# A change to a kernel

A Trainium2 kernel in raw Bass. Each change is traced through the code before it is run; then its result is given, and at the end why.

## The inputs

From the reference program:

~~~python
kernel_name = 'mk_xattn_ffn_d1_seqx_r4_c09d8c'
~~~

The reference program's inputs, by name, type and shape:

~~~text
x: float32 [8, 100, 256]
ctx_1024: float32 [8, 361, 256]
L0_ffn_ln1_g: float32 [256]
L0_ffn_ln1_b: float32 [256]
L0_ffn_attn_w: float32 [256, 256]
L0_ffn_ln2_g: float32 [256]
L0_ffn_ln2_b: float32 [256]
L0_ffn_gate_w: float32 [8, 256]
L0_ffn_gate_proj: float32 [8, 1024, 256]
L0_ffn_up_proj: float32 [8, 1024, 256]
L0_ffn_down_proj: float32 [8, 256, 1024]
~~~

## The kernel

This version passes the check below. Parts that the changes do not touch are left out, as marked.

~~~python
from contextlib import ExitStack
import concourse.bass as bass
from concourse import mybir
F32 = mybir.dt.float32
BF16 = mybir.dt.bfloat16
U32 = mybir.dt.uint32
I32 = mybir.dt.int32
ALU = mybir.AluOpType
ACT = mybir.ActivationFunctionType
AX_X = mybir.AxisListType.X
NB = 8
J = 100
NI = 361
H = 256
HC = H // 128
F = 1024
FC = F // 128
NE = 8
BR = 25
KB = 16
NK = -(-NI // BR)
CB = 4
CR = CB * BR
NC = -(-NI // CR)
ROWS = [min(CR, NI - c * CR) for c in range(NC)]
BLOCKS = [min(CB, NK - c * CB) for c in range(NC)]
W = J + NK - 1
END_K, END_R = (NI - 1) // BR, (NI - 1) % BR
GC = 3
G = 4
PG = NB // 2
LAG = [0, 1, 2, 3, 4]
BIG = 1e30
EPS = 1e-5
RING = 3
TOP = 2
ST = 128
NT = (TOP * NB * J + NE * (ST - 1)) // ST
MT = -(-NB * J // ST)
EW = 3 * HC * F
def align_and_route(nc, x, ctx_t, ctx_n, ln, attn_t, gate_t, gate_proj, up_proj, down_proj, out):
    with ExitStack() as stack:
        def sb(name, shape, dt=F32):
            return stack.enter_context(nc.sbuf_tensor(name, shape, dt))
        def sem(name):
            return stack.enter_context(nc.semaphore(name))
        bank = [stack.enter_context(nc.psum_tensor(f"bank{i}", [128, 512], F32)) for i in range(8)]
        rows_out = nc.dram_tensor("distance_rows", (NK * BR, NB, J), F32, kind="Internal").ap()
        rows_back = nc.dram_tensor("path_rows", (NK * BR, NB, J), F32, kind="Internal").ap()
        normed = nc.dram_tensor("normed_rows", (NB * J, H), F32, kind="Internal").ap()
        weights = sb("weights", [128, RING, EW])
        big = sb("big", [128, BR, W])
        cost = sb("cost", [128, W + 1, BR + 1])
        shared = sb("shared", [128, W * (BR + 1) * 2])
        trail = sb("trail", [128, W, 2 * BR + 1], BF16)
        stage = sb("stage", [128, NC, NB, J])
        ctxn = sb("ctxn", [128, NC, NB, H])
        xs = sb("xs", [128, NB, H])
        xn = sb("xn", [128, NB, H])
        xT = sb("xT", [128, HC, NB, J])
        attn_w = sb("attn_w", [128, HC, H])
        gate_w = sb("gate_w", [128, HC, NE])
        ln_w = sb("ln_w", [128, 4, HC])
        ident = sb("ident", [128, 128])
        quarter = sb("quarter", [128, CR])
        seed = sb("seed", [128, 2 * BR], BF16)
        first = sb("first", [128, 2])
        bn6 = sb("bn6", [128, 3, NB, 6])
        mv = sb("mv", [128, 3, NB, 2])
        std = sb("std", [128, 3, NB])
        rstd = sb("rstd", [128, 3, NB])
        shift = sb("shift", [128, 3, NB])
        aa = sb("aa", [128, NC, NB])
        eps = sb("eps", [128, 1])
        best = sb("best", [128, 2, BR])
        step_in = sb("step_in", [128, 2, 2 * BR], BF16)
        top = sb("top", [128, NB, 8])
        topi = sb("topi", [128, NB, 8], U32)
        tops = sb("tops", [128, NB, 2])
        iota_e = sb("iota_e", [128, NE])
        picked = sb("picked", [128, TOP, NB, NE])
        chosen = sb("chosen", [128, NB, NE], BF16)
        before = sb("before", [128, ST], BF16)
        ones = sb("ones", [128, 128], BF16)
        count = sb("count", [128, NE])
        steps = sb("steps", [128, MT])
        more = sb("more", [128, NE, MT])
        tiles = sb("tiles", [128, NE])
        zero8 = sb("zero8", [128, NE])
        ends = sb("ends", [128, NE])
        base = sb("base", [128, NE])
        place = sb("place", [128, NB, NE])
        hit = sb("hit", [128, TOP, NB, NE])
        placef = sb("placef", [128, TOP, NB])
        slot = sb("slot", [128, TOP, NB], U32)
        inner = sb("inner", [128, TOP, NB], U32)
        outer = sb("outer", [128, TOP, NB])
        tile_no = sb("tile_no", [128, NT])
        passed = sb("passed", [128, NT, NE])
        tile_e = sb("tile_e", [128, NT])
        wrap = sb("wrap", [128, 2, NT])
        tile_w = sb("tile_w", [128, NT])
        table = sb("table", [1, 2, NT], I32)
        ends_i = sb("ends_i", [1, NE], I32)
        row_no = sb("row_no", [128, ST])
        tile_first = sb("tile_first", [128, NT])
        batch_at = sb("batch_at", [128, NB])
        row_at = sb("row_at", [128, 1])
        w_rest = sb("w_rest", [128, NB, TOP])
        w_part = sb("w_part", [128, 3, NB, TOP], BF16)
        part = sb("part", [128, 5, NT])
        behind = sb("behind", [128, 1])
        slot_w = sb("slot_w", [128, NT])
        slot_t = sb("slot_t", [128, NT])
        empty = sb("empty", [128, NT])
        fetch = sb("fetch", [128, NT], U32)
        target = sb("target", [128, NT], U32)
        flat = cost[:, :, :].rearrange("p s r -> p (s r)")
        act_g = flat[:, 0:1024].rearrange("p (q f) -> p q f", q=2)
        hid = flat[:, 1024:2048].rearrange("p (q f) -> p q f", q=2)
        row_in = flat[:, 2048:2560].rearrange("p (q h) -> p q h", q=2)
        flat = big[:, :, :].rearrange("p r w -> p (r w)")
        hidT = flat[:, 0:1024].rearrange("p (q f s) -> p q f s", q=2, f=4)
        tT = flat[:, 1024:1536].rearrange("p (q c s) -> p q c s", q=2, c=HC)
        scaled = flat[:, 1536:2048].rearrange("p (q h) -> p q h", q=2)
        ctxT = [shared[:, HC * NB * c * CR:HC * NB * (c * CR + ROWS[c])].rearrange("p (k b r) -> p k b r", k=HC, b=NB)
                for c in range(NC)]
        sq = cost[:, :, :].rearrange("p s r -> p (s r)")[:, 2048:2048 + H]
        xsq = cost[:, :, :].rearrange("p s r -> p (s r)")[:, BR + 1:BR + 1 + HC * NB * J].rearrange(
            "p (c b j) -> p c b j", c=HC, b=NB)
        least = xn[:, :, :].rearrange("p b h -> p (b h)")[:, 1024:1024 + 2 * GC * BR].rearrange(
            "p (q s r) -> p q s r", q=2, s=GC)
        bb = xn[0:CR, :, :].rearrange("p b h -> p (b h)")[:, 0:NB * J].rearrange("p (h n) -> p h n", h=2)
        half = shared[:, :].bitcast(BF16)
        NA = W * (BR + 1) * 2
        ups = half[:, 0:NA].rearrange("p (s r t) -> p s r t", s=W, t=2)
        goes = half[:, NA:2 * NA].rearrange("p (s r t) -> p s r t", s=W, t=2)
        spare = ctxn[:, :, :, :].rearrange("p c b h -> p (c b h)")
        zs = spare[:, 0:NB * H].rearrange("p (b h) -> p b h", b=NB)
        hs = spare[:, NB * H:2 * NB * H].rearrange("p (b h) -> p b h", b=NB)
        n = TOP * NB
        match = half[:, 0:n * ST].rearrange("p (n s) -> p n s", n=n)
        marks = half[:, n * ST:n * (ST + 5 * NT)].rearrange("p (n k t) -> p n k t", n=n, k=5)
        in_tile = half[:, n * (ST + 5 * NT):n * (ST + 6 * NT)].rearrange("p (n t) -> p n t", n=n)
        wflat = weights[:, :, :].rearrange("p r n -> p (r n)")
        s_x = sem("x_loaded")
        s_ct = [sem(f"ctx_t_loaded{c}") for c in range(NC)]
        s_cn = [sem(f"ctx_n_loaded{c}") for c in range(NC)]
        s_small = sem("small_loaded")
        s_w = [sem(f"expert_loaded{i}") for i in range(RING)]
        s_pool = sem("constants_ready")
        s_v = sem("vector_step")
        s_var = sem("variances_ready")
        s_std = sem("std_ready")
        s_norm = sem("normed_ready")
        s_tr = sem("transposed")
        s_trc = sem("transposed_copied")
        s_xsq = sem("squares_of_x")
        s_bb = sem("column_norms_ready")
        s_aa = sem("row_norms_ready")
        s_dot = sem("products_ready")
        s_sqd = sem("squares_ready")
        s_dist = sem("distances_ready")
        s_skew = [sem(f"distances_skewed{c}") for c in range(NC)]
        s_rows = [sem(f"distance_rows_stored{c}") for c in range(NC)]
        s_prow = [sem(f"path_rows_stored{c}") for c in range(NC)]
        s_back = sem("path_steps")
        s_path = sem("path_copied")
        s_unskew = [sem(f"path_staged{c}") for c in range(NC)]
        s_exp = sem("expanded")
        s_x2 = sem("residual_added")
        s_mv = [sem(f"variances{n}") for n in range(3)]
        s_dev = [sem(f"deviations{n}") for n in range(3)]
        s_scale = [None, sem("scales1"), sem("scales2")]
        s_y = sem("second_norm")
        s_z = sem("third_norm")
        s_zt = sem("third_norm_turned")
        s_ztc = sem("third_norm_copied")
        s_att = sem("attn_ready")
        s_h = sem("h_ready")
        s_t = sem("t_ready")
        s_tt = sem("t_turned")
        s_ttc = sem("t_copied")
        s_log = sem("logits_ready")
        s_sum = sem("x_plus_h_ready")
        s_dif = sem("gate_difference")
        s_sig = sem("gate_weights")
        s_gu = sem("gate_up_ready")
        s_silu = sem("silu_ready")
        s_hid = sem("hidden_ready")
        s_ht = sem("hidden_turned")
        s_htc = sem("hidden_copied")
        s_down = sem("down_ready")
        s_o = sem("tile_scaled")
        s_in = sem("tile_inputs_ready")
        s_in_t = sem("tile_inputs_turned")
        s_ready = sem("experts_ready")
        s_rank = sem("ranks_ready")
        s_pick = sem("choices_for_ranks")
        s_match = sem("slots_matched")
        s_heavy = sem("weights_marked")
        s_marks = sem("slots_filled")
        s_index = sem("slot_tokens_ready")
        s_saved = sem("normed_rows_stored")
        s_table = sem("tables_ready")
        s_row = [sem(f"tile_rows_loaded{p}") for p in range(2)]
        s_init = sem("output_started")
        s_added = sem("tile_added")
        block = stack.enter_context(nc.Block())
        POOL_FIRST = 4
        POOL_EARLY = 7
        POOL_ALL = POOL_EARLY + 15
        assert W % GC == 0 and GC == 3
        COPIES = [(76, W), (44, 76), (12, 44), (8, 12), (4, 8), (0, 4)]
        D_BANK = [4, 5, 6, 7, 2, 3]
        @block.sync
        def _(sp):
            sp.dma_start(xs[0:J, :, :], x).then_inc(s_x, 16)
            for c in range(NC):
                n, o = ROWS[c], HC * NB * c * CR
                sp.dma_start(shared[:, o:o + HC * NB * n], ctx_t[:, o:o + HC * NB * n]).then_inc(s_ct[c], 16)
                sp.dma_start(ctxn[0:n, c, :, :], ctx_n[c * CR:c * CR + n, :, :]).then_inc(s_cn[c], 16)
            sp.dma_start(attn_w[:, :, :], attn_t).then_inc(s_small, 16)
            sp.dma_start(gate_w[:, :, :], gate_t).then_inc(s_small, 16)
            sp.dma_start(ln_w[:, :, :], ln).then_inc(s_small, 16)
            sp.wait_ge(s_pool, POOL_EARLY)
            for c in range(NC):
                sp.wait_ge(s_rows[c], 16)
                for k in range(c * CB, c * CB + BLOCKS[c]):
                    sp.dma_start(big[k:128:KB, :, k:k + J],
                                 rows_out[k * BR:(k + 1) * BR, :, :].rearrange("r b j -> b r j")
                                 ).then_inc(s_skew[c], 16)
            def load_expert(e):
                r = weights[:, e % RING, :]
                n = HC * F
                sp.dma_start(r[:, 0:n], gate_proj[e]).then_inc(s_w[e % RING], 16)
                sp.dma_start(r[:, n:2 * n], up_proj[e]).then_inc(s_w[e % RING], 16)
                sp.dma_start(r[:, 2 * n:3 * n], down_proj[e]).then_inc(s_w[e % RING], 16)
            for e in range(RING):
                load_expert(e)
            for n, c in enumerate(reversed(range(NC))):
                sp.wait_ge(s_path, len(COPIES) - NC + 1 + n)
                for k in range(c * CB, c * CB + BLOCKS[c]):
                    sp.dma_start(rows_back[k * BR:(k + 1) * BR, :, :].rearrange("r b j -> b r j"),
                                 big[k:128:KB, :, k:k + J]).then_inc(s_prow[c], 16)
            for e in range(RING):
                sp.wait_ge(s_w[e], 48)
                sp.sem_inc(s_ready, 1)
            sp.wait_ge(s_t, PG)
            sp.dma_start(normed.rearrange("(b j) h -> j b h", b=NB), zs[0:J, :, :]).then_inc(s_saved, 16)
            sp.wait_ge(s_sum, PG)
            sp.dma_start(out[0:NB * J, :].rearrange("(b j) h -> j b h", b=NB), xs[0:J, :, :]).then_inc(s_init, 16)
            sp.wait_ge(s_table, 1)
            for e in range(RING, NE):
                last_tile = sp.value_load(ends_i[0:1, e - RING:e - RING + 1], min_val=0, max_val=NT)
                sp.wait_ge(s_down, last_tile * 2 + 1)
                load_expert(e)
                sp.wait_ge(s_w[e % RING], 48 * (e // RING + 1))
                sp.sem_inc(s_ready, 1)
        @block.gpsimd
        def _(pool):
            pool.memset(ident[:, :], 0.0).then_inc(s_pool, 1)
            pool.memset(eps[:, :], EPS).then_inc(s_pool, 1)
            pool.wait_ge(s_pool, 2)
            pool.affine_select(out=ident[:, :], in_=ident[:, :], compare_op=ALU.not_equal, fill=1.0,
                               base=0, pattern=[[-1, 128]], channel_multiplier=1).then_inc(s_pool, 1)
            pool.memset(quarter[:, :], 0.25).then_inc(s_pool, 1)
            pool.memset(stage[:, NC - 1, :, :], 0.0).then_inc(s_pool, 1)
            pool.memset(big[:, :, :], BIG).then_inc(s_pool, 1)
            pool.memset(cost[:, 0, :], BIG).then_inc(s_pool, 1)
            pool.iota(iota_e[:, :], pattern=[[1, NE]], base=0, channel_multiplier=0,
                      allow_small_or_imprecise_dtypes=True).then_inc(s_pool, 1)
            pool.iota(steps[:, :], pattern=[[ST, MT]], base=0, channel_multiplier=0,
                      allow_small_or_imprecise_dtypes=True).then_inc(s_pool, 1)
            pool.iota(tile_no[:, :], pattern=[[1, NT]], base=0, channel_multiplier=0,
                      allow_small_or_imprecise_dtypes=True).then_inc(s_pool, 1)
            pool.memset(zero8[:, :], 0.0).then_inc(s_pool, 1)
            pool.memset(ones[:, :], 1.0).then_inc(s_pool, 1)
            pool.memset(before[:, :], 1.0).then_inc(s_pool, 1)
            pool.iota(row_no[:, :], pattern=[[1, ST]], base=0, channel_multiplier=0,
                      allow_small_or_imprecise_dtypes=True).then_inc(s_pool, 1)
            pool.iota(tile_first[:, :], pattern=[[ST, NT]], base=0, channel_multiplier=0,
                      allow_small_or_imprecise_dtypes=True).then_inc(s_pool, 1)
            pool.iota(batch_at[:, :], pattern=[[J, NB]], base=0, channel_multiplier=0,
                      allow_small_or_imprecise_dtypes=True).then_inc(s_pool, 1)
            pool.iota(row_at[:, :], pattern=[[0, 1]], base=1, channel_multiplier=1,
                      allow_small_or_imprecise_dtypes=True).then_inc(s_pool, 1)
            pool.iota(behind[:, :], pattern=[[0, 1]], base=NB * J + 1, channel_multiplier=1,
                      allow_small_or_imprecise_dtypes=True).then_inc(s_pool, 1)
            pool.wait_ge(s_pool, POOL_EARLY + 11)
            pool.affine_select(out=before[:, :], in_=before[:, :], compare_op=ALU.is_gt, fill=0.0,
                               base=0, pattern=[[1, ST]], channel_multiplier=-1).then_inc(s_pool, 1)
            for c in range(NC):
                pool.wait_ge(s_dist, 2 * c + 2)
                nr = BLOCKS[c] * BR
                pool.dma_start(rows_out[c * CR:c * CR + nr, :, :], stage[0:nr, c, :, :]).then_inc(s_rows[c], 16)
            pool.wait_ge(s_dot, 2 * NC)
            pool.memset(ups[:, :, :, 1], 1.0).then_inc(s_pool, 1)
            pool.memset(ups[:, W - 1, 0, 0:1], 0.0).then_inc(s_pool, 1)
            pool.memset(goes[:, W - 1, 0, 0:1], 0.0).then_inc(s_pool, 1)
            for g in range(PG):
                pool.wait_ge(s_h, g + 1)
                pool.tensor_tensor(xs[0:J, 2 * g:2 * g + 2, :], xs[0:J, 2 * g:2 * g + 2, :],
                                   hs[0:J, 2 * g:2 * g + 2, :], ALU.add).then_inc(s_sum, 1)
            def fetch_rows(t):
                if t >= 2:
                    pool.wait_ge(s_in_t, t - 1)
                pool.indirect_dma_start(row_in[:, t % 2, :], None, normed[:, :],
                                        bass.IndirectOffsetOnAxis(ap=fetch[:, t:t + 1], axis=0)
                                        ).then_inc(s_row[t % 2], 16)
            pool.wait_ge(s_saved, 16)
            pool.wait_ge(s_index, 1)
            for t in range(4):
                fetch_rows(t)
            pool.wait_ge(s_init, 16)
            pool.wait_ge(s_index, 2)
            for t in range(NT):
                if t + 4 < NT:
                    fetch_rows(t + 4)
                pool.wait_ge(s_o, t + 1)
                if t:
                    pool.wait_ge(s_added, 16 * t)
                pool.indirect_dma_start(out[:, :], bass.IndirectOffsetOnAxis(ap=target[:, t:t + 1], axis=0),
                                        scaled[:, t % 2, :], None, compute_op=ALU.add).then_inc(s_added, 16)
            pool.wait_ge(s_added, 16 * NT)
        @block.scalar
        def _(act):
            act.wait_ge(s_var, 1)
            act.wait_ge(s_pool, POOL_FIRST)
            nc.scalar.activation(std[0:J, 0, :], mv[0:J, 0, :, 1], ACT.Sqrt, bias=eps[0:J, :]).then_inc(s_std, 1)
            for h in range(2):
                for c in range(HC):
                    act.wait_ge(s_tr, HC * h + c + 1)
                    nc.scalar.activation(xT[:, c, G * h:G * h + G, :],
                                         bank[2 * c + h][:, 0:G * J].rearrange("p (b j) -> p b j", b=G),
                                         ACT.Copy, scale=-2.0).then_inc(s_trc, 1)
            def row_norms(c):
                act.wait_ge(s_cn[c], 16)
                for b in range(NB):
                    if c + b:
                        act.wait_ge(s_aa, c * NB + b)
                    nc.scalar.activation(sq[0:ROWS[c], :], ctxn[0:ROWS[c], c, b, :], ACT.Square,
                                         accum_out=aa[0:ROWS[c], c, b:b + 1]).then_inc(s_aa, 1)
            row_norms(0)
            for c in range(NC):
                if c + 1 < NC - 1:
                    row_norms(c + 1)
                for h in range(2):
                    act.wait_ge(s_sqd, 2 * c + h + 1)
                    v = stage[0:ROWS[c], c, G * h:G * h + G, :]
                    nc.scalar.activation(v, v, ACT.Sqrt).then_inc(s_dist, 1)
            def stage_path(c):
                act.wait_ge(s_prow[c], 16 * BLOCKS[c])
                nr = BLOCKS[c] * BR
                act.dma_start(stage[0:nr, c, :, :], rows_back[c * CR:c * CR + nr, :, :]).then_inc(s_unskew[c], 16)
            for s0, s1 in COPIES:
                if s0 == 0:
                    stage_path(NC - 1)
                act.wait_ge(s_back, W - s0)
                nc.scalar.activation(big[:, :, s0:s1].rearrange("p r w -> p w r"),
                                     trail[:, s0:s1, 2:2 * BR + 1:2][:, :, ::-1],
                                     ACT.Copy).then_inc(s_path, 1)
            for c in reversed(range(NC - 1)):
                stage_path(c)
            def deviation(n, g):
                act.wait_ge(s_mv[n], g + 1)
                nc.scalar.activation(std[0:J, n, 2 * g:2 * g + 2], mv[0:J, n, 2 * g:2 * g + 2, 1],
                                     ACT.Sqrt, bias=eps[0:J, :]).then_inc(s_dev[n], 1)
            def norm(n, g, src, ready):
                act.wait_ge(s_scale[n], g + 1)
                for b in (2 * g, 2 * g + 1):
                    last = nc.scalar.activation(zs[0:J, b, :], src[0:J, b, :], ACT.Identity,
                                                scale=rstd[0:J, n, b:b + 1], bias=shift[0:J, n, b:b + 1])
                last.then_inc(ready, 1)
            def copy_turned(g, first_bank, gain, turned, copied):
                act.wait_ge(turned, g + 1)
                for c in range(HC):
                    last = nc.scalar.activation(xT[:, c, 2 * g:2 * g + 2, :],
                                                bank[first_bank + g % 2][:, 2 * c * J:2 * (c + 1) * J].rearrange(
                                                    "p (b j) -> p b j", b=2),
                                                ACT.Identity, scale=ln_w[:, gain, c:c + 1],
                                                bias=ln_w[:, gain + 1, c:c + 1])
                last.then_inc(copied, 1)
            act.wait_ge(s_small, 48)
            for turn in range(1, PG + 4):
                g1, g2, g3 = turn - 1, turn - 2, turn - 4
                if g1 < PG:
                    deviation(0, g1)
                if 0 <= g2 < PG:
                    deviation(1, g2)
                if 0 <= g3 < PG:
                    deviation(2, g3)
                if 0 <= g2 < PG:
                    if g2 == 0:
                        act.wait_ge(s_exp, PG)
                    norm(1, g2, xn, s_z)
                if 0 <= g3 < PG:
                    act.wait_ge(s_zt, g3 + 1)
                    norm(2, g3, hs, s_t)
                if 0 <= g2 < PG:
                    copy_turned(g2, 0, 0, s_zt, s_ztc)
                if 0 <= g3 < PG:
                    act.wait_ge(s_att, g3 + 1)
                    copy_turned(g3, 2, 2, s_tt, s_ttc)
            act.wait_ge(s_dif, 1)
            nc.scalar.activation(tops[0:J, :, :], tops[0:J, :, :], ACT.Sigmoid).then_inc(s_sig, 1)
            def silu(n, q):
                act.wait_ge(s_gu, n + 1)
                if not isinstance(n, int) or n >= 2:
                    act.wait_ge(s_hid, n - 1)
                nc.scalar.activation(act_g[:, q, :], bank[q][:, :], ACT.Silu).then_inc(s_silu, 1)
            def copy_hidden(n, q):
                act.wait_ge(s_ht, n + 1)
                if not isinstance(n, int) or n >= 2:
                    act.wait_ge(s_down, n)
                nc.scalar.activation(hidT[:, q, :, :], bank[4 + q][:, :].rearrange("p (f j) -> p f j", f=4),
                                     ACT.Copy).then_inc(s_htc, 1)
            def tile(t, p):
                silu(2 * t + 1, 1)
                copy_hidden(2 * t, 0)
                silu(2 * t + 2, 0)
                copy_hidden(2 * t + 1, 1)
            silu(0, 0)
            tile(0, 0)
            with act.Fori(0, (NT - 2) // 2) as i:
                tile(2 * i + 1, 1)
                tile(2 * i + 2, 0)
            silu(2 * NT - 1, 1)
            copy_hidden(2 * NT - 2, 0)
            copy_hidden(2 * NT - 1, 1)
        @block.vector
        def _(dve):
            done = [0]
            def link(ins):
                done[0] += 1
                ins.then_inc(s_v, 1)
                dve.wait_ge(s_v, done[0])
            dve.wait_ge(s_x, 16)
            for b in range(NB):
                last = nc.vector.bn_stats(out=bn6[0:J, 0, b, :], in_=xs[0:J, b, :])
            link(last)
            for b in range(NB):
                last = nc.vector.bn_aggr(out=mv[0:J, 0, b, :], in_=bn6[0:J, 0, b, :])
            last.then_inc(s_var, 1)
            dve.wait_ge(s_std, 1)
            dve.wait_ge(s_var, 1)
            link(nc.vector.reciprocal(rstd[0:J, 0, :], std[0:J, 0, :]))
            for b in range(NB):
                nc.vector.tensor_scalar(xn[0:J, b, :], xs[0:J, b, :], mv[0:J, 0, b, 0:1], rstd[0:J, 0, b:b + 1],
                                        ALU.subtract, ALU.mult).then_inc(s_norm, 1)
            for h in range(2):
                for c in range(HC):
                    dve.wait_ge(s_trc, HC * h + c + 1)
                    v = xT[:, c, G * h:G * h + G, :]
                    nc.vector.tensor_tensor(xsq[:, c, G * h:G * h + G, :], v, v, ALU.mult).then_inc(s_xsq, 1)
            dve.wait_ge(s_pool, POOL_EARLY)
            nc.vector.memset(seed[:, :], 0.0)
            nc.vector.tensor_reduce(first[:, 0:1], ident[:, 0:128:KB], AX_X, ALU.add)
            link(nc.vector.tensor_reduce(first[:, 1:2], ident[:, END_K:128:KB], AX_X, ALU.add))
            nc.vector.tensor_scalar(cost[:, 0, 0:1], first[:, 0:1], -BIG, BIG, ALU.mult, ALU.add)
            at = 2 * (BR - 1 - END_R) + 1
            link(nc.vector.tensor_copy(seed[:, at:at + 1], first[:, 1:2]))
            for n in range(2 * NC):
                c, h = n // 2, n % 2
                if n == 2 * NC - 4:
                    r = ROWS[NC - 1]
                    dve.wait_ge(s_cn[NC - 1], 16)
                    for b in range(NB):
                        last = nc.vector.scalar_tensor_tensor(weights[0:r, RING - 1, b * H:(b + 1) * H],
                                                              ctxn[0:r, NC - 1, b, :], 1.0, ctxn[0:r, NC - 1, b, :],
                                                              ALU.mult, ALU.mult, accum_out=aa[0:r, NC - 1, b:b + 1])
                    link(last)
                dve.wait_ge(s_dot, n + 1)
                if c == 0:
                    dve.wait_ge(s_bb, h + 1)
                    link(nc.vector.tensor_copy(bb[:, h, :], bank[h][0:CR, 0:G * J]))
                if c < NC - 1:
                    dve.wait_ge(s_aa, NB * (c + 1))
                for b in range(G * h, G * h + G):
                    o = slice((b % G) * J, (b % G + 1) * J)
                    last = nc.vector.scalar_tensor_tensor(stage[0:ROWS[c], c, b, :], bank[D_BANK[n % 6]][0:ROWS[c], o],
                                                          aa[0:ROWS[c], c, b:b + 1], bb[0:ROWS[c], h, o],
                                                          ALU.add, ALU.add)
                link(last)
                v = stage[0:ROWS[c], c, G * h:G * h + G, :]
                nc.vector.tensor_scalar(v, v, 0.0, None, ALU.max).then_inc(s_sqd, 1)
            def choice(s, stage_of):
                up_c = cost[:, s + 1:s + 1 + GC, 0:BR]
                dg_c, lf_c = cost[:, s:s + GC, 0:BR], cost[:, s:s + GC, 1:BR + 1]
                up_o = ups[:, s:s + GC, BR:0:-1, 0]
                dg_o, lf_o = goes[:, s:s + GC, BR:0:-1, 0], goes[:, s:s + GC, BR - 1::-1, 1]
                low = least[:, s // GC % 2, :, :]
                ins = [(low, up_c, lf_c, ALU.min), (up_o, up_c, lf_c, ALU.is_le), (dg_o, dg_c, low, ALU.is_le),
                       (up_o, dg_o, up_o, ALU.is_lt), (lf_o, dg_o, up_o, ALU.is_equal)][stage_of]
                nc.vector.tensor_tensor(*ins).then_inc(s_v, 1)
                done[0] += 1
                return done[0]
# ... lines 498 to 522 left out
            for k in range(5):
                made[k] = choice(W - GC, k)
                dve.wait_ge(s_v, made[k])
            dve.wait_ge(s_pool, POOL_ALL)
            down = [(p & 16) | min((p & 15) + 1, 15) for p in range(32)]
            for m in (ups, goes):
# ... lines 529 to 545 left out
            def two(a, g):
                return a[0:J, 2 * g:2 * g + 2, :]
            def pair(i):
                return bank[i][0:J, :].rearrange("p (b h) -> p b h", b=2)
# ... lines 550 to 617 left out
            link(nc.vector.tensor_tensor(more[:, :, :], count[:, :].unsqueeze(2).to_broadcast([128, NE, MT]),
                                         steps[:, :].unsqueeze(1).to_broadcast([128, NE, MT]), ALU.is_gt))
            link(nc.vector.tensor_reduce(tiles[:, :], more[:, :, :], AX_X, ALU.add))
            link(nc.vector.tensor_tensor_scan(ends[:, :], tiles[:, :], zero8[:, :], 0.0, ALU.add, ALU.add))
# ... lines 622 to 676 left out
            def inputs(t, p):
                dve.wait_ge(s_in_t, t + 1)
                if not isinstance(t, int) or t >= 2:
                    dve.wait_ge(s_gu, 2 * t - 2)
                for c in range(HC):
                    last = nc.vector.tensor_scalar(tT[:, p, c, :], bank[7][:, c * ST:(c + 1) * ST],
                                                   ln_w[:, 2, c:c + 1], ln_w[:, 3, c:c + 1], ALU.mult, ALU.add)
                last.then_inc(s_in, 1)
            def hidden(n, q):
                dve.wait_ge(s_silu, n + 1)
                if not isinstance(n, int) or n >= 2:
                    dve.wait_ge(s_ht, n - 1)
                nc.vector.tensor_tensor(hid[:, q, :], act_g[:, q, :], bank[2 + q][:, :], ALU.mult).then_inc(s_hid, 1)
            def scale(t, p):
                dve.wait_ge(s_down, 2 * t + 3)
                if not isinstance(t, int) or t >= 2:
                    dve.wait_ge(s_added, 16 * (t - 1))
                nc.vector.tensor_scalar(scaled[:, p, :], bank[6][:, 0:H], slot_w[:, bass.ds(t, 1)], None,
                                        ALU.mult).then_inc(s_o, 1)
# ... lines 696 to 700 left out
            def tile(t, p):
                inputs(t + 1, 1 - p)
                hidden(2 * t + 1, 1)
                scale(t - 1, 1 - p)
                hidden(2 * t + 2, 0)
# ... lines 706 to 714 left out
        def _(pe):
            pe.wait_ge(s_pool, POOL_FIRST)
            for h in range(2):
                for c in range(HC):
# ... lines 719 to 743 left out
            def keep_awake(n):
                for _ in range(n):
                    nc.tensor.matmul(bank[3][:, 0:256], ident[:, :], attn_w[:, 0, :], start=True, stop=True)
# ... lines 747 to 756 left out
            def turn_pair(g, first_bank, ready, turned, copied):
                pe.wait_ge(ready, g + 1)
                if g >= 2:
                    pe.wait_ge(copied, g - 1)
                for c in range(HC):
                    for b in range(2):
                        o = (2 * c + b) * J
                        last = nc.tensor.transpose(bank[first_bank + g % 2][:, o:o + J],
                                                   zs[0:J, 2 * g + b, c * 128:(c + 1) * 128], ident[0:J, 0:J])
                last.then_inc(turned, 1)
# ... lines 767 to 819 left out
            def expert(t):
                return pe.value_load(table[0:1, 0, bass.ds(t, 1)], min_val=0, max_val=NE - 1)
            def place_of(t):
                return pe.value_load(table[0:1, 1, bass.ds(t, 1)], min_val=0, max_val=(RING - 1) * EW)
            def turn_in(t, p, loads):
                pe.wait_ge(s_row[p], 16 * loads)
                if not isinstance(t, int) or t >= 1:
                    pe.wait_ge(s_in, t)
                for c in range(HC):
                    last = nc.tensor.transpose(bank[7][:, c * ST:(c + 1) * ST],
                                               row_in[:, p, c * 128:(c + 1) * 128],
                                               ident[:, :])
                last.then_inc(s_in_t, 1)
            def gate_up(n, q, p, at):
                if not isinstance(n, int) or n >= 2:
                    pe.wait_ge(s_hid, n - 1)
                for k in range(2):
                    for c in range(HC):
                        nc_o = (k * HC + c) * F + q * 512
                        last = nc.tensor.matmul(bank[2 * k + q][:, :], tT[:, p, c, :], wflat[:, bass.ds(at + nc_o, 512)],
                                                start=(c == 0), stop=(c == HC - 1))
                last.then_inc(s_gu, 1)
            def first_half(t, p):
                e, at = expert(t), place_of(t)
                pe.wait_ge(s_ready, e + 1)
                pe.wait_ge(s_in, t + 1)
                gate_up(2 * t, 0, p, at)
            def turn_hidden(n, q):
                pe.wait_ge(s_hid, n + 1)
                if not isinstance(n, int) or n >= 2:
                    pe.wait_ge(s_htc, n - 1)
                for f in range(4):
                    last = nc.tensor.transpose(bank[4 + q][:, f * ST:(f + 1) * ST], hid[:, q, f * 128:(f + 1) * 128],
                                               ident[:, :])
                last.then_inc(s_ht, 1)
            def down(n, q, t, p, at):
                pe.wait_ge(s_htc, n + 1)
                if q == 0 and (not isinstance(t, int) or t >= 1):
                    pe.wait_ge(s_o, t)
                for f in range(4):
                    o = 2 * HC * F + (4 * q + f) * H
                    last = nc.tensor.matmul(bank[6][:, 0:H], hidT[:, q, f, :],
                                            wflat[:, bass.ds(at + o, H)], start=(q == 0 and f == 0), stop=(q == 1 and f == 3))
                last.then_inc(s_down, 1)
# ... lines 864 to 922 left out
def kernel(x, ctx_1024, L0_ffn_ln1_g, L0_ffn_ln1_b, L0_ffn_attn_w, L0_ffn_ln2_g, L0_ffn_ln2_b,
# ... lines 924 to 927 left out
    def by_partition(a, axis):
        a = np.moveaxis(np.asarray(a), axis, 0)
        return np.moveaxis(a.reshape((a.shape[0] // 128, 128) + a.shape[1:]), 0, 1)
# ... lines 931 to 945 left out
    for name, a in laid.items():
        arrays[name] = np.ascontiguousarray(a)
        args.append(nc.dram_tensor(name, a.shape, mybir.dt.from_np(a.dtype), kind="ExternalInput").ap())
    args.append(nc.dram_tensor("out", (NB * J + ST, H), F32, kind="ExternalOutput").ap())
# ... lines 950 to 953 left out
~~~

## The check

Each version is built for the chip and then run in the instruction-level simulator with its race detector on. The run must end, and the outputs must be finite and agree with the reference within bounds. A version can fail by a data race, a semaphore race, a deadlock, NaN or inf, wrong values, a read of memory that it has not written, or a refusal by the build. The simulator fills memory that was never written with NaN and refuses most reads of bytes that still belong to an earlier tile.

## Change 1, to the kernel above

~~~diff
--- before.py
+++ after.py
@@ -209,7 +209,7 @@
         block = stack.enter_context(nc.Block())
         POOL_FIRST = 4
         POOL_EARLY = 7
-        POOL_ALL = POOL_EARLY + 15
+        POOL_ALL = POOL_EARLY + 16
         assert W % GC == 0 and GC == 3
         COPIES = [(76, W), (44, 76), (12, 44), (8, 12), (4, 8), (0, 4)]
         D_BANK = [4, 5, 6, 7, 2, 3]
@@ -279,6 +279,8 @@
             pool.memset(before[:, :], 1.0).then_inc(s_pool, 1)
             pool.iota(row_no[:, :], pattern=[[1, ST]], base=0, channel_multiplier=0,
                       allow_small_or_imprecise_dtypes=True).then_inc(s_pool, 1)
+            pool.wait_ge(s_pool, POOL_EARLY + 2)
+            pool.memset(steps[:, 0:1], -1.0).then_inc(s_pool, 1)
             pool.iota(tile_first[:, :], pattern=[[ST, NT]], base=0, channel_multiplier=0,
                       allow_small_or_imprecise_dtypes=True).then_inc(s_pool, 1)
             pool.iota(batch_at[:, :], pattern=[[J, NB]], base=0, channel_multiplier=0,
@@ -287,7 +289,7 @@
                       allow_small_or_imprecise_dtypes=True).then_inc(s_pool, 1)
             pool.iota(behind[:, :], pattern=[[0, 1]], base=NB * J + 1, channel_multiplier=1,
                       allow_small_or_imprecise_dtypes=True).then_inc(s_pool, 1)
-            pool.wait_ge(s_pool, POOL_EARLY + 11)
+            pool.wait_ge(s_pool, POOL_EARLY + 12)
             pool.affine_select(out=before[:, :], in_=before[:, :], compare_op=ALU.is_gt, fill=0.0,
                                base=0, pattern=[[1, ST]], channel_multiplier=-1).then_inc(s_pool, 1)
             for c in range(NC):
~~~

### Trace

1. Hunks in order.
   - `POOL_ALL` goes from `POOL_EARLY + 15` = 22 to `POOL_EARLY + 16` = 23; it is a threshold on `s_pool`.
   - After the `row_no` iota come `pool.wait_ge(s_pool, POOL_EARLY + 2)` (9) and `pool.memset(steps[:, 0:1], -1.0)`, which adds one increment. The write covers column 0 of `steps`, [128, 7] F32.
   - The wait before `affine_select` on `before` goes from 18 to 19.

2. Count of `s_pool`. `ident` 1, `eps` 2, select of `ident` 3, `quarter` 4, `stage` 5, `big` 6, `cost` 7, `iota_e` 8, `steps` 9, `tile_no` 10, `zero8` 11, `ones` 12, `before` 13, `row_no` 14, new memset 15, `tile_first` 16, `batch_at` 17, `row_at` 18, `behind` 19, select of `before` 20, `ups[..., 1]` 21, the two corner memsets 22 and 23. `POOL_ALL` = 23 is the exact total, so `dve.wait_ge(s_pool, POOL_ALL)` can be met and asks for every increment. `POOL_FIRST` = 4 and `POOL_EARLY` = 7 lie before the insertion and keep their meaning.

3. Does the wait of 19 still cover `before`? When it is reached, exactly 19 increments have been issued, so it needs all of them, the memset at 13 included. With the old 18 it would have been one short of all 19 issued, though still past the memset at 13. This closes.

4. Is the new write ordered after the iota on `steps`? The iota is increment 9, and the wait asks for 9 while 14 have been issued. Could numbers 10 to 14 fill the count while the iota is unfinished? The Trainium skill's GPSIMD reference says an instruction completes only when all eight cores are done, and that core k starts N+1 after its own share of N. No core can then finish a later share before its share of the iota, so the increments cannot overtake it, and 9 implies the iota has landed. All waiting increments come from one queue, so no second source can meet the wait. Column 0 is also written by the same core per partition in both instructions. No race here.

5. Can the wait block forever? It asks for 9 increments from instructions already ahead of it on the Pool queue, of which only the select of `ident` waits (for 2). No cycle.

6. Operand legality: F32 SBUF, [128, 1], memset on Pool, value -1.0. The address is a multiple of four bytes. `steps` keeps its size, so there is no space growth.

7. Who reads `steps`? The printed reader is `more = count > steps` with `ALU.is_gt` on the vector engine, after the `POOL_ALL` wait. The read is therefore ordered behind the new memset, and no printed line reads the old column.

8. What changes in value? `steps` was 0, 128, 256, 384, 512, 640, 768; now it is -1, 128, ..., 768. For `count` = 200: 200 > -1, 200 > 128, not > 256, giving `tiles` = 2 as before. For 1: 1 > -1 gives 1, as before. For 128: 1 in both. For 800: 7 in both. Only `count` = 0 differs: 0 > 0 was false, 0 > -1 is true, so `tiles` goes from 0 to 1.

9. Does an empty expert with one tile overflow `NT`? `NT` = (1600 + 1016) // 128 = 20. With k experts in use, their tiles total at most (1600 + 127k) // 128, plus 8 - k empties. k = 8: 20. k = 7: 2489 // 128 = 19, plus 1 = 20. k = 6: 2362 // 128 = 18, plus 2 = 20. k = 2: 14 + 6 = 20. The total never exceeds 20, so `ends` stays within the `max_val=NT` of `value_load`.

10. Is an empty tile harmless? Unused tail tiles already exist whenever the total is below 20, and the loop runs all `NT`. Slots without tokens have `empty`, `behind` (base 801) and the extra `ST` rows of `out`. Lines 622 to 676, which build `base`, `fetch` and `target`, are left out. The increasing `ends` scan gives each expert whole tiles, with the empty one placed between others. With 1600 choices over 8 experts an empty one is also unlikely, in which case all values are identical.

11. Does the expert reload hang? `sp.wait_ge(s_down, last_tile * 2 + 1)` for expert e uses `ends[e - 3]`. The tiles before that end belong to experts up to e - 3. Expert 3 waits on tiles of expert 0, whose weights are in the first ring loads; expert 7 waits on tiles up to expert 4, loaded two turns earlier. An empty expert's tile asks for `s_ready` e + 1, at most 8: 3 from the first loop plus 5 reloads. No cycle arises.

12. Weighing. The thresholds agree with the shifted count, and the strict comparison gives the same tile number for every positive count. The riskiest access is the rewrite of `steps[:, 0:1]` after its iota, closed by `pool.wait_ge(s_pool, POOL_EARLY + 2)`; its reader is closed by `dve.wait_ge(s_pool, POOL_ALL)`. What remains open is a left-out use of `steps` or of a literal threshold. The forecast is a pass.

Verdict before the run: it passes the check (chance of passing: 92 in 100).

### Result

The version passed the check.

## Why change 1 passed

A near version failed with a data race:

~~~text
RaceCondition: Single-core race (core 0)
WRITE(steps) without proper synchronization with prior op WRITE(steps) which is Pool instruction #14, but this WRITE is only synchronized with Pool instructions through #13.
Prior Instruction I-231 :  PL Iota out=[dt.float32@steps_set:[[7, 128], [1, 7]]] pattern=[[128, 7]] base=0 channel_multiplier=0  update:S[constants_ready]++1
Current Instruction I-238 :  PL Memset wait:S[constants_ready]>=8 out=[dt.float32@steps_set:[[7, 128], [1, 1]]] mode=Const constant=3212836864  update:S[constants_ready]++1
~~~

From that version to this one:

~~~diff
--- before.py
+++ after.py
@@ -280,5 +280,5 @@
             pool.iota(row_no[:, :], pattern=[[1, ST]], base=0, channel_multiplier=0,
                       allow_small_or_imprecise_dtypes=True).then_inc(s_pool, 1)
-            pool.wait_ge(s_pool, POOL_EARLY + 1)
+            pool.wait_ge(s_pool, POOL_EARLY + 2)
             pool.memset(steps[:, 0:1], -1.0).then_inc(s_pool, 1)
             pool.iota(tile_first[:, :], pattern=[[ST, NT]], base=0, channel_multiplier=0,
~~~

The place most easily broken is the second write of `steps` column 0: `pool.iota(steps[:, :], ...)` writes all seven columns and the new memset rewrites the first. Counting `s_pool`, the iota is increment 9. `pool.wait_ge(s_pool, POOL_EARLY + 2)` asks for 9, so it covers that write.

The near version differs only in asking for `POOL_EARLY + 1` = 8, which stops at the `iota_e` iota. Its message names the pair, `Iota` I-231 and `Memset` I-238 with `wait:S[constants_ready]>=8`: the iota is Pool instruction #14 and the memset is ordered only through #13. The rule comes from the message: the checker wants a later Pool write synchronized with the earlier Pool write of the same bytes, here by a wait that covers it, even on one queue.

The other thresholds moved with the added increment. `before` is increment 13, and the wait of 19 asks for all 19 issued. `POOL_ALL` = 23 equals the total, and the vector engine waits for it before the printed `more` comparison reads `steps`.

The value -1.0 adds a tile only to an expert with count 0. The total stays at most 20 = `NT`.

On a chip. No chip run of this version is shown, and a pass in the simulator leaves that open.

The trace in hindsight. The forecast was right. Steps 2 and 4 decided it: the iota is increment 9 and the added wait asks for 9. The near run supports this, since 8 fails.

Step 11 is false in one place: expert 4 "loaded two turns earlier" than expert 7. In `for e in range(RING, NE)` it is loaded three iterations earlier, and the absence of a cycle is unaffected. Test each other number against the code: 23, 19, 9, 7 columns and 20 hold.

Step 10 rested on the left-out lines 622 to 676 and on a guess that an empty expert is unlikely. The pass settles the left-out thresholds and uses of `steps` for the tested inputs only; whether any expert was empty there is not shown.

To carry over. When a Pool instruction rewrites part of a buffer that an earlier Pool instruction filled, count the semaphore increments up to that earlier write and check that the wait reaches it. When the added instruction also increments, recount every later threshold on that semaphore.
